# A change to a kernel

A Trainium2 kernel in raw Bass. Each change is traced through the code before it is run; then its result is given, and at the end why.

## The inputs

From the reference program:

~~~python
kernel_name = 'mk_vit_tower_d2_tok_img256_r4_cf2a62'
~~~

The reference program's inputs, by name, type and shape:

~~~text
x: float32 [4, 64, 64, 64]
L0_tok_qkv_w: float32 [192, 64]
L0_tok_qkv_b: float32 [192]
L0_tok_proj_w: float32 [64, 64]
L0_tok_proj_b: float32 [64]
L0_attn_W_qkv: float32 [192, 64]
L0_attn_W_proj: float32 [64, 64]
L0_attn_b_proj: float32 [64]
L0_attn_temperature: float32 [1]
L0_ffn_route_id: int32 [64]
L0_ffn_Wi: float32 [128, 64]
L0_ffn_bi: float32 [128]
L0_ffn_Wr: float32 [2, 16, 128, 128]
L0_ffn_br: float32 [2, 16, 128]
L0_ffn_Ws: float32 [2, 1, 128, 128]
L0_ffn_bs: float32 [2, 1, 128]
L0_ffn_Wo: float32 [64, 128]
L0_ffn_bo: float32 [64]
L1_attn_Wqkv: float32 [64, 192]
L1_attn_bqkv: float32 [192]
L1_ffn_weight: float32 [1, 8, 64, 64]
L1_ffn_proj_w: float32 [8, 64]
L1_ffn_proj_b: float32 [8]
L1_ffn_scale: float32 [1, 1, 64]
~~~

## The kernel

This version passes the check below. Parts that the changes do not touch are left out, as marked.

~~~python
from contextlib import ExitStack
import numpy as np
import concourse.bass as bass
from concourse import mybir
F32 = mybir.dt.float32
BF16 = mybir.dt.bfloat16
I32 = mybir.dt.int32
ALU = mybir.AluOpType
ACT = mybir.ActivationFunctionType
AX = mybir.AxisListType
P = 128
B, H, W, C = 4, 64, 64, 64
NH, HD = 8, 8
TOK = B * H * W
TILES = TOK // P
WIN = 8
QP = 4
NQ = QP * QP
HALF = 3
KS = QP + 2 * HALF
NKL = KS * KS
NKT = WIN * WIN
PW = W + 2 * HALF
# ... lines 24 to 26 left out
TINY = 2.0 ** -126
HID, NEXP, NLAY = 128, 16, 2
NG = 8
EPS = 1e-5
ALPHA = 0.99
STRIPS = H // QP
# ... lines 33 to 35 left out
def shape_tables():
# ... lines 37 to 46 left out
    cos, sin = np.cos(ang), np.sin(ang) * np.where(d % 2 == 0, -1.0, 1.0)[:, None]
# ... lines 48 to 54 left out
    row = np.arange(P)
# ... lines 56 to 81 left out
    t["decay_q"] = np.tile((ALPHA ** (i + 1) / np.sqrt(C))[None, :], (P, 2)).astype(np.float32)
    keep = (np.arange(TOK // 256) % STRIPS != STRIPS - 1).astype(np.float32)
# ... lines 84 to 86 left out
    spread = np.zeros((P, 4, P), np.float32)
# ... lines 88 to 93 left out
def build(nc, a, out):
    ctx = ExitStack()
    with ctx:
        def sb(name, shape, dt=F32):
            return ctx.enter_context(nc.sbuf_tensor(name, shape, dt))
        def sem(name):
            return ctx.enter_context(nc.semaphore(name))
        bank = {n: ctx.enter_context(nc.psum_tensor("ps_" + n, [P, 512], F32)) for n in ("T", "J1", "AV", "OT")}
# ... lines 102 to 105 left out
        ident = sb("ident", [P, P])
        cos, sin = sb("cos", [P, 512]), sb("sin", [P, 512])
        q_mask, ones_h = sb("q_mask", [P, NH]), sb("ones_h", [P, 4, 32])
        q_rows = sb("q_rows", [P, P])
        decay, decay_q, decay_k = sb("decay", [P, P]), sb("decay_q", [P, 256]), sb("decay_k", [P, 1])
        w_qk, w_qk_swap, w_v1, w_p1 = sb("w_qk", [P, 128]), sb("w_qk_swap", [P, 128]), sb("w_v1", [P, C]), sb("w_p1", [P, C])
        w_p1_rows, b_v1, bias1 = sb("w_p1_rows", [P, 2, C]), sb("b_v1", [P, P]), sb("bias1", [P, C])
        key_shift, head_row = sb("key_shift", [P, P]), sb("head_row", [P, 2])
        top_rows, ones_32 = sb("top_rows", [P, 8, C]), sb("ones_32", [P, 2, 32])
        w_kq2, w_v2, w_p2, bias2 = sb("w_kq2", [P, P]), sb("w_v2", [P, C]), sb("w_p2", [P, 4, C]), sb("bias2", [P, C])
        temp = sb("temp", [P, 1])
        w_i, b_i = sb("w_i", [P, HID]), sb("b_i", [P, 1])
        experts = sb("experts", [P, NLAY, NEXP + 1, HID + 1])
        shared = sb("shared", [P, NLAY, HID + 1])
        w_o, b_o = sb("w_o", [P, C]), sb("b_o", [P, C])
        w_qT, w_kT, w_qk3, w_v3 = sb("w_qT", [P, P]), sb("w_kT", [P, P]), sb("w_qk3", [P, P]), sb("w_v3", [P, C])
        w_gate, b_gate = sb("w_gate", [P, P]), sb("b_gate", [P, 1])
        w_parts, lane_mask = sb("w_parts", [P, 16, 2, 4, 32], BF16), sb("lane_mask", [P, 4])
        spread_f, spread = sb("spread_f", [P, 4 * P]), sb("spread", [P, 4 * P], BF16)
        lane_sum_f, lane_sum = sb("lane_sum_f", [P, 32]), sb("lane_sum", [P, 2, 32], BF16)
        w_scale = sb("w_scale", [P, C])
        route_i, route_f, route_ok, route_x = sb("route_i", [1, 64], I32), sb("route_f", [1, 64]), sb("route_ok", [1, 64]), sb("route_x", [1, 64], I32)
        minus_half = sb("minus_half", [P, 4])
        zeros = sb("zeros", [C, HALF * PW])
        xin = sb("xin", [P, 4, C])
        xT = sb("xT", [P, 512])
        t_cos, t_sin, rot = sb("t_cos", [P, 512]), sb("t_sin", [P, 512]), sb("rot", [P, 2, 512])
        prob1, rec1, aT1 = sb("prob1", [P, 4, 512]), sb("rec1", [P, 256]), sb("aT1", [P, 512])
        top1, top1_T = sb("top1", [P, 4, 32]), sb("top1_T", [P, P], BF16)
        tile_a, tile_b = sb("tile_a", [P, 2, 1024]), sb("tile_b", [P, 2, 1024])
        q_block, v_patch = tile_a, tile_b[0:NKL, :, :].rearrange("k a (p c) -> k a p c", c=C)
        key_st, key_patch, key_rows = sb("key_st", [P, KS * PW]), sb("key_patch", [P, 2, 8 * NKL]), sb("key_rows", [P, 2, 8 * NKL])
        q_st = sb("q_st", [P, P])
        m_sb, mT = sb("m_sb", [P, P]), sb("mT", [P, 2, P], BF16)
        rec2 = sb("rec2", [P, P])
        rstd_warm = sb("table_warm", [P, 1])
        xn = sb("xn", [P, 4, C])
        xnp = sb("xnp", [P, 2, 512])
        kpad, q_sb, v_sb = sb("kpad", [C, 2, WIN * PW]), sb("q_sb", [P, 2, 512]), sb("v_sb", [P, 2, 4, C])
# ... lines 145 to 148 left out
        xn_fg, xn_r = sb("xn_fg", [P, 2, P]), sb("xn_r", [P, 2, P])
        keep = sb("keep", [P, 2, NSTRIP])
        hidT = sb("hidT", [P, 3, 256])
        w_exp = sb("w_exp", [P, NLAY, HID + 1])
        ud3, kd3, v3, sd3 = sb("ud3", [P, 256]), sb("kd3", [P, 2, P]), sb("v3", [P, 2, C]), sb("sd3", [P, 2, P])
        state = sb("state", [P, 4, C])
# ... lines 155 to 157 left out
        x_parts = [tile_a[:, :, :].rearrange("p a n -> p (a n)").bitcast(BF16), tile_b[:, :, :].rearrange("p a n -> p (a n)").bitcast(BF16)]
        PARTS = 96
        w_bin, w_rest = key_patch[0:PARTS, :, :].rearrange("p a n -> p (a n)")[:, 0:1024], key_rows[0:PARTS, :, :].rearrange("p a n -> p (a n)")[:, 0:1024]
        w_high, w_mid, w_sel = rot[0:PARTS, 0, :].bitcast(BF16), rot[0:PARTS, 1, :].bitcast(BF16), q_sb[0:PARTS, 0, :].bitcast(BF16)
        ysum, yo = sb("ysum", [P, 256]), sb("yo", [P, 2, C])
        k_d = nc.dram_tensor("k_d", (B, C, PW * PW), F32, kind="Internal").ap()
        v_d = nc.dram_tensor("v_d", (B, PW * PW, C), F32, kind="Internal").ap()
        q_d = nc.dram_tensor("q_d", (NSTRIP, P, P), F32, kind="Internal").ap()
# ... lines 166 to 171 stand in the diff
        s_parts = sem("gate_weights_split")
        s_placed = sem("gate_weights_placed")
        s_gate_w = sem("gate_weights_in")
        s_clear = sem("gate_rows_cleared")
        s_bias = sem("window_bias")
        def named(prefix, *names):
            return {n: sem(prefix + "_" + n) for n in names}
        def times(count, most=None):
            if isinstance(count, int):
                return max(min(count, most) if most else count, 0) + 1
            return count + 1
        s_settled = sem("settled")
        def settle(eng):
            eng.sem_inc(s_settled, 1)
        T1 = named("tok", "x_in", "xT_ps", "xT_sb", "qk_ps", "rope_mul", "rope", "k_ps", "k_sb", "v_ps", "v_sb", "max_ps", "max_done", "top_ps", "top_sb",
                   "scores", "exp_done", "av_done", "rec_done", "attn_out", "proj", "h_done")
        T2 = named("loc", "q_in", "k_in", "edge_in0", "edge_in1", "v_in0", "v_in1", "q_block", "k_patch", "max_ps", "max_done", "maxT", "negmax",
                   "scores", "exp_done", "av_done", "rec_done", "attn_out", "proj", "h_done")
        L = named("pre", "stats", "mv", "veps", "rstd", "xn", "xT_ps", "xT_sb", "kq_ps", "v_ps", "k_sb", "q_sb", "v_sb", "stored0", "stored1",
                  "padded", "biased")
        FF = named("ffn", "stats", "mv", "veps", "rstd", "xn", "xT_ps", "xT_sb", "w_in", "hid_ps", "hid_sb", "biased", "out_ps", "h_done")
        RT = named("ret", "stats", "mv", "veps", "rstd", "xn", "xT_ps", "xT_sb", "uv_ps", "ud", "v", "kd", "s_ps", "sd", "state", "out_ps", "h_done")
        BN = named("bin", "stats", "mv", "veps", "rstd", "xn", "xs", "g_ps", "gates", "x_ps", "xg", "x_in", "w_ps", "sign", "clip",
                   "y_part", "ysum", "y_ps", "y", "stored")
# ... lines 196 to 232 left out
        def pairs(eng, part, end=1):
            part(0, 0)
            part(0, 1)
            with eng.Fori(1, NT // 2 - end) as j:
                part(j, 0)
                part(j, 1)
            for j in range(NT // 2 - end, NT // 2):
# ... lines 240 to 243 left out
        def before(j, par):
            return (j, 0) if par == 1 else (j - 1, 1)
        NT = TOK // 512
        NS = TOK // 256
# ... lines 248 to 278 stand in the diff
                    sp.dma_start(v_d[b, at:at + HALF * PW, :].rearrange("n c -> (n c)").rearrange("(p n) -> p n", p=C), zeros[:, :]).then_inc(L["padded"], 16)
                inner = v_d[b, HALF * PW:(PW - HALF) * PW, :].rearrange("(r w) c -> r w c", w=PW)
                for at in (0, PW - HALF):
                    sp.dma_start(inner[:, at:at + HALF, :], zeros[:, 0:HALF * C].rearrange("r (w c) -> r w c", c=C)).then_inc(L["padded"], 16)
            def store_rows(b, w, par):
# ... lines 284 to 286 left out
                sp.dma_start(k_d[bass.ds(b, 1), :, bass.ds((w * WIN + HALF) * PW, WIN * PW)].rearrange("a c n -> (a c) n"),
                             kpad[:, par, :]).then_inc(L["stored%d" % par], 16)
                sp.wait_ge(L["q_sb"], times((i + 1) * 2))
                settle(sp)
                sp.dma_start(q_d[bass.ds(i * 2, 2), :, :].rearrange("t (x c) n -> c (t x) n", c=C),
# ... lines 292 to 294 left out
                for y in range(2):
                    dst = v_d[bass.ds(b, 1), bass.ds((w * WIN + HALF + y) * PW, 7 * PW), :].rearrange("a n c -> (a n) c")
# ... lines 297 to 306 left out
            def strip_in(b, s, par):
# ... lines 308 to 310 left out
                for x in range(2):
                    n = KS * PW - 32 * x
                    sp.dma_start(key_st[rows_of(x), 0:n], k_d[bass.ds(b, 1), :, bass.ds(s * (QP * PW) + 32 * x, n)].rearrange("a c n -> (a c) n")).then_inc(T2["k_in"], 16)
                sp.wait_ge(T2["q_block"], times(i))
                settle(sp)
                sp.dma_start(q_st[:, :], q_d[bass.ds(i, 1), :, :].rearrange("a r n -> (a r) n")).then_inc(T2["q_in"], 16)
                sp.wait_ge(T2["scores"], credited((i - 1) * 2))
                settle(sp)
                sp.dma_start(key_rows[EDGE[0]:C + EDGE[1] + 1, par, :], a["edge"][bass.ds(s, 1), :, :].rearrange("a x n -> (a x) n")).then_inc(T2["edge_in%d" % par], 16)
                sp.wait_ge(T2["av_done"], credited((i - 1) * 2))
                settle(sp)
                for r in range(KS):
                    src = v_d[bass.ds(b, 1), bass.ds((s * QP + r) * PW, PW), :].rearrange("a n c -> (a n) c")
                    sp.dma_start(v_patch[r * KS:(r + 1) * KS, par, :, :], bass.AP(src.tensor, src.offset, [[C, KS], [QP * C, 16], [1, C]])).then_inc(T2["v_in%d" % par], 16)
            with sp.Fori(0, B) as b:
                with sp.Fori(0, STRIPS // 2) as pair:
# ... lines 327 to 333 stand in the diff
                e = sp.value_load(route_x[0:1, bass.ds(i, 1)], min_val=0, max_val=NEXP)
                sp.dma_start(w_exp[:, :, :], experts[:, :, bass.ds(e, 1), :].rearrange("p l a n -> p l (a n)")).then_inc(FF["w_in"], 16)
            def store(i):
                sp.wait_ge(BN["y"], times(i + 1))
                settle(sp)
                sp.dma_start(o_v[:, bass.ds(i * 2, 2), :], yo[:, :, :]).then_inc(BN["stored"], 16)
            def spread_in(g, par):
                sp.wait_ge(BN["xg"], times(g + 1))
                sp.wait_ge(BN["w_ps"], times((g - 1) * 8))
                for part in range(3):
                    for n in range(4):
                        sp.dma_start(x_parts[par][32 * part:32 * (part + 1), 1024 * n:1024 * (n + 1)], xg[32 * n:32 * (n + 1), :]).then_inc(BN["x_in"], 16)
            def strips(j, par):
                if not isinstance(j, int) or j < NS:
# ... lines 348 to 352 left out
                    spread_in(g, par)
            sp.wait_ge(T2["h_done"], times(NS))
            sp.dma_start(w_bin, a["w_bin"]).then_inc(s_gate_w, 16)
            staggered(sp, strips)
# ... lines 357 to 374 stand in the diff
            def inv_std(name, q, i):
                _, _, veps, rstd = ln_sb[name]
                gp.wait_ge(q["veps"], times(i + 1))
                gp.tensor_tensor(rstd[:, :], veps[:, :], minus_half[:, 0:veps.shape[1]], ALU.pow).then_inc(q["rstd"], 1)
            with gp.Fori(0, NT) as i:
                inv_std("pre", L, i)
                gp.wait_ge(L["xn"], times((i + 1) * 4))
                settle(gp)
                gp.tensor_tensor(h[:, bass.ds(i * 4, 4), :], h[:, bass.ds(i * 4, 4), :],
                                 bias2[:, :].rearrange("p (a c) -> p a c", a=1).broadcast_to((P, 4, C)), ALU.add).then_inc(L["biased"], 1)
            gp.wait_ge(T1["scores"], times(NT * 2))
            def strip_patches(i, par):
                gp.wait_ge(T2["q_in"], times((i + 1) * 16))
                gp.wait_ge(T2["scores"], credited((i - 1) * 2))
# ... lines 389 to 404 left out
            def strips(j, par):
# ... lines 406 to 408 left out
                if e is not None:
                    inv_std("ffn", FF, e)
                    gp.wait_ge(FF["xn"], times((e + 1) * 2))
                    settle(gp)
                    gp.tensor_tensor(h[:, bass.ds(e * 2, 2), :], h[:, bass.ds(e * 2, 2), :],
                                     b_o[:, :].rearrange("p (a c) -> p a c", a=1).broadcast_to((P, 2, C)), ALU.add).then_inc(FF["biased"], 1)
                if f is not None:
                    inv_std("ret", RT, f)
            staggered(gp, strips)
        @block.tensor
        def _(pe):
            def turn(src, width, n, q, k):
                settle(pe)
                for t in range(n):
                    mm = pe.transpose(bank["T"][0:width, t * P:(t + 1) * P], src(t), ident[:, :])
# ... lines 424 to 433 stand in the diff
                pe.wait_ge(T1["x_in"], times((i + 1) * 16))
                pe.wait_ge(T1["rope_mul"], times((i - 1) * 2 + 1))
                pe.wait_ge(T1["v_sb"], times(i * 4))
                turn(lambda t: xin[:, t, :], C, 4, T1, "xT_ps")
            def tok_qk(i):
# ... lines 439 to 442 left out
                pe.matmul(bank["T"][:, :], w_qk[:, :], xT[:, :], start=True, stop=True)
                pe.matmul(bank["J1"][:, :], w_qk_swap[:, :], xT[:, :], start=True, stop=True).then_inc(T1["qk_ps"], 1)
            def tok_keys(i, par):
                pe.wait_ge(T1["rope"], times(i + 1))
                settle(pe)
                pe.matmul(bank["J1"][:, :], key_shift[:, :], rot[:, par, :], start=True, stop=True).then_inc(T1["k_ps"], 1)
# ... lines 449 to 518 left out
            def tok(j, par):
# ... lines 520 to 529 left out
                if not last or i + 1 < NT:
# ... lines 531 to 533 left out
                if not last or i + 2 < NT:
                    tok_qk(i + 2)
            tok_turn(0)
            tok_qk(0)
            tok_keys(0, 0)
            tok_v(0)
            tok_turn(1)
            tok_max(0, 0)
# ... lines 542 to 547 stand in the diff
                turn(lambda t: xn[:, t, :], C, 4, L, "xT_ps")
            def pre(j, par):
                i = j * 2 + par
                if not isinstance(i, int) or i + 1 < NT:
                    pre_turn(i + 1)
# ... lines 553 to 556 left out
                pe.matmul(bank["J1"][:, :], w_kq2[:, :], xnp[:, par, :], start=True, stop=True).then_inc(L["kq_ps"], 1)
# ... lines 558 to 601 left out
            def values(j, par, g):
                i = j * 2 + par
                if g == 0:
                    pe.wait_ge(T2["v_in%d" % par], times((j + 1) * 16 * KS))
                    pe.wait_ge(T2["attn_out"], times(i))
                pe.wait_ge(T2["exp_done"], times(i * 4 + 2 * g + 2))
                settle(pe)
                sums = bank["OT"][:, 0:P].rearrange("m (r p c) -> m p r c", r=QP, c=QP)
                attn = bank["AV"][:, :].rearrange("m (a r p c) -> m p a r c", a=4, r=QP, c=QP)
                for hd in range(4):
                    for x in range(2):
                        for e in range(2):
                            m = slice(32 * (2 * x + e), 32 * (2 * x + e + 1))
                            at = prob1[0:NKL, 2 * g + x, :].rearrange("k (p h r c) -> k h p r c", p=4, h=NH, r=QP)[:, 4 * e + hd, :, :, :]
                            pe.matmul(sums[m, 4 * g:4 * g + 4, :, :], ones_h[0:NKL, hd, :], at, start=hd == 0, stop=hd == 3)
                for u in range(4):
                    for x in range(2):
                        for e in range(2):
                            m = slice(32 * (2 * x + e), 32 * (2 * x + e + 1))
                            at = prob1[0:NKL, 2 * g + x, u * P + C * e:u * P + C * (e + 1)].rearrange("k (a r c) -> k a r c", a=4, r=QP)
                            mm = pe.matmul(attn[m, 4 * g + u, :, :, :], v_patch[:, par, 8 * x + 4 * g + u, 32 * e:32 * (e + 1)], at, start=True, stop=True)
                mm.then_inc(T2["av_done"], 1)
# ... lines 624 to 639 left out
            def strip(j, par):
                i = j * 2 + par
                first, last = isinstance(i, int) and i == 0, isinstance(i, int) and i == NS - 1
# ... lines 643 to 648 left out
                values(j, par, 0)
                if not last:
                    peak(*after(j, par), 1)
                values(j, par, 1)
                if not last:
# ... lines 654 to 660 stand in the diff
                def weights(k, half, d):
                    settle(pe)
                    for oh in range(2):
                        for a in range(2):
                            at = (2 * (k % 2) + a) * 4 + k // 2
                            mm = pe.matmul(d[:, a * 512 + oh * 256:a * 512 + (oh + 1) * 256], w_parts[:, at, oh, :, :].rearrange("r i o -> r (i o)"),
# ... lines 667 to 713 left out
                if r is not None:
# ... lines 715 to 719 left out
                    mm.then_inc(RT["xT_ps"], 1)
                if p is not None:
                    pe.wait_ge(BN["ysum"], times(p + 1))
                    pe.wait_ge(BN["y"], times(p))
                    pe.wait_ge(FF["xT_sb"], times(turns))
# ... lines 725 to 727 left out
                    for t in range(2):
                        mm = pe.matmul(bank["T"][:, 256 + t * C:256 + (t + 1) * C], ysum[:, t * P:(t + 1) * P], w_scale[:, :], start=True, stop=True)
                    mm.then_inc(BN["y_ps"], 1)
                if f is not None:
                    pe.wait_ge(FF["w_in"], times((f + 1) * 16))
                    pe.wait_ge(FF["hid_sb"], times(f * 3 + 1))
                    settle(pe)
                    pe.matmul(bank["J1"][:, 0:256], w_exp[:, 0, 0:HID], hidT[:, 0, :], start=True, stop=True).then_inc(FF["hid_ps"], 1)
                if q is not None:
                    signed(q, 2)
# ... lines 738 to 743 stand in the diff
                    for t in range(2):
                        mm = pe.matmul(bank["OT"][:, 256 + t * C:256 + (t + 1) * C], xrT[:, t * P:(t + 1) * P], w_v3[:, :], start=True, stop=True)
                    mm.then_inc(RT["uv_ps"], 1)
                if g is not None:
                    pe.wait_ge(FF["xT_sb"], times(turns))
# ... lines 749 to 752 left out
                    pe.matmul(bank["T"][:, 0:256], w_gate[:, :], xfgT[:, :], start=True, stop=True).then_inc(BN["g_ps"], 1)
# ... lines 754 to 757 left out
                if f is not None:
                    pe.wait_ge(FF["hid_sb"], times(f * 3 + 2))
                    settle(pe)
                    pe.matmul(bank["J1"][:, 0:256], w_exp[:, 1, 0:HID], hidT[:, 1, :], start=True, stop=True).then_inc(FF["hid_ps"], 1)
                if g is not None:
# ... lines 763 to 768 stand in the diff
                    mm.then_inc(BN["x_ps"], 1)
                if q is not None:
                    reduce(q, 4)
                if r is not None:
                    pe.wait_ge(RT["ud"], times(r + 1))
                    pe.wait_ge(RT["v"], times(r + 1))
                    pe.wait_ge(RT["kd"], times((r + 1) * 2))
# ... lines 776 to 778 left out
                    for t in range(2):
                        mm = pe.matmul(bank["OT"][:, 384 + t * C:384 + (t + 1) * C], kd3[:, t, :], v3[:, t, :], start=True, stop=True)
                    mm.then_inc(RT["s_ps"], 1)
                if f is not None:
                    pe.wait_ge(FF["hid_sb"], times(f * 3 + 3))
# ... lines 784 to 795 left out
                if r is not None:
                    pe.wait_ge(RT["sd"], times(r + 1))
                    pe.wait_ge(RT["state"], times((r + 1) * 2))
                    settle(pe)
                    for t in range(2):
                        pe.matmul(bank["OT"][:, 256 + t * C:256 + (t + 1) * C], sd3[:, t, :], v3[:, t, :], start=True, stop=False)
                        mm = pe.matmul(bank["OT"][:, 256 + t * C:256 + (t + 1) * C], ud3[:, t * P:(t + 1) * P], state[:, 2 * par + t, :], start=False, stop=True)
                    mm.then_inc(RT["out_ps"], 1)
                if n is not None:
                    if isinstance(n, int) and n == 0:
                        pe.wait_ge(s_placed, 13)
                        pe.wait_ge(s_clear, 2)
                    pe.wait_ge(BN["x_in"], times((n + 1) * 192))
                if q is not None:
                    signed(q, 6)
                if n is not None:
                    weights(0, 1 - par, ring(8, par))
                if q is not None:
                    reduce(q, 6)
# ... lines 815 to 822 stand in the diff
                act.activation(xT[0:C, :].rearrange("c (n r w) -> c n r w", n=8, r=WIN),
                               bank["T"][0:C, :].rearrange("c (r n w) -> c n r w", n=8, r=WIN), ACT.Copy).then_inc(T1["xT_sb"], 1)
            def tok_keys(i, par):
                act.wait_ge(T1["k_ps"], times(i + 1))
                for e in range(2):
                    act.activation(k_tok[par][:, e, :], bank["J1"][:, :], ACT.Copy, scale=head_row[:, e:e + 1]).then_inc(T1["k_sb"], 1)
            def tok_v(i, par):
                act.wait_ge(T1["v_ps"], times(i + 1))
                act.wait_ge(T1["av_done"], times(i - 1))
                for ab in range(2):
                    for e in range(2):
                        m = slice(C * ab, C * (ab + 1))
                        at = HD * (2 * e + ab)
                        act.activation(v_tok[par][m, :, 4 * e:4 * e + 4, at:at + HD],
                                       bank["T"][m, 0:256].rearrange("k (p h d) -> k p h d", p=4, d=HD)[:, :, 4 * e:4 * e + 4, :], ACT.Copy).then_inc(T1["v_sb"], 1)
            def tok(j, par):
# ... lines 839 to 846 left out
                if not last or i + 1 < NT:
                    tok_keys(i + 1, 1 - par)
                    tok_v(i + 1, 1 - par)
                if not last or i + 2 < NT:
                    tok_turned(i + 2)
            tok_turned(0)
            tok_keys(0, 0)
# ... lines 854 to 859 stand in the diff
                act.activation(xnp[0:C, par, :], bank["T"][0:C, :], ACT.Copy).then_inc(L["xT_sb"], 1)
            def pre(j, par):
                i = j * 2 + par
                if not isinstance(i, int) or i + 1 < NT:
# ... lines 864 to 866 left out
                act.activation(kpad[:, par, :].rearrange("c (r w) -> c r w", w=PW)[:, :, HALF:HALF + W],
# ... lines 868 to 930 left out
        def _(dve):
            def moments(name, q, i, src):
                stats, mv, veps, _ = ln_sb[name]
                n = stats.shape[1]
                for t in range(n):
                    dve.bn_stats(stats[:, t, :], src(t)).then_inc(q["stats"], 1)
# ... lines 937 to 941 left out
                dve.tensor_scalar(veps[:, :], mv[:, :, 1], EPS, None, ALU.add).then_inc(q["veps"], 1)
            def normalize(name, q, i, src, dst, turned, count):
                _, mv, _, rstd = ln_sb[name]
                dve.wait_ge(q["rstd"], times(i + 1))
                dve.wait_ge(turned, times(count))
                for t in range(mv.shape[1]):
                    s = src(t)
                    d = dst(t)
                    if len(d.shape) == 3:
                        s = s.rearrange("p (a c) -> p a c", a=1).broadcast_to((P, 2, C))
                    dve.tensor_scalar(d, s, mv[:, t, 0:1], rstd[:, t:t + 1], ALU.subtract, ALU.mult).then_inc(q["xn"], 1)
            def rows(t0, n):
# ... lines 954 to 982 stand in the diff
                dve.tensor_tensor(t_cos[:, :], bank["T"][:, :], cos[:, :], ALU.mult).then_inc(T1["rope_mul"], 1)
                dve.tensor_tensor(t_sin[:, :], bank["J1"][:, :], sin[:, :], ALU.mult).then_inc(T1["rope_mul"], 1)
                dve.wait_ge(T1["rope_mul"], times((i + 1) * 2))
                dve.wait_ge(T1["scores"], times((i - 1) * 2))
                dve.tensor_tensor(rot[:, par, :], t_cos[:, :], t_sin[:, :], ALU.add).then_inc(T1["rope"], 1)
            def tok_rows(i):
                dve.wait_ge(T1["proj"], times(i + 1))
                settle(dve)
                dve.tensor_tensor(rows(i * 4, 4), bank["OT"][:, 0:256].rearrange("p (t c) -> p t c", t=4),
                                  bias1[:, :].rearrange("p (a c) -> p a c", a=1).broadcast_to((P, 4, C)), ALU.add).then_inc(T1["h_done"], 1)
            def tok_normalize(i):
                dve.wait_ge(T1["av_done"], times(i + 1))
                dve.reciprocal(rec1[:, :], bank["AV"][:, 256:512]).then_inc(T1["rec_done"], 1)
# ... lines 996 to 1000 left out
            def tok_max(i):
                dve.wait_ge(T1["top_ps"], times(i))
                for j in range(4):
                    dve.wait_ge(T1["max_ps"], times(i * 2 + j // 2 + 1))
                    dve.tensor_reduce(top1[:, j, 0:NH], s_tok[j][:, :].rearrange("q (w k) -> q w k", k=NKT), AX.X, ALU.max).then_inc(T1["max_done"], 1)
            def tok(j, par):
                i = j * 2 + par
                last = isinstance(i, int)
                if not last or i + 1 < NT:
# ... lines 1010 to 1012 left out
                if not last or i + 2 < NT:
                    tok_rope(i + 2, par)
                tok_normalize(i)
            tok_rope(0, 0)
            tok_max(0)
# ... lines 1018 to 1023 stand in the diff
                i = j * 2 + par
                last = isinstance(i, int)
                if not last or i + 1 < NT:
                    pre_norm(i + 1)
                if not last or i + 2 < NT:
                    moments("pre", L, i + 2, row((i + 2) * 4))
                dve.wait_ge(L["kq_ps"], times(i + 1))
                dve.wait_ge(L["stored%d" % par], times(j * 64))
                for t in range(2):
                    dve.tensor_scalar(q_sb[C:P, par, t * 256:(t + 1) * 256].rearrange("c (p r w) -> c p r w", p=16, r=QP),
                                      bank["J1"][C:P, t * 256:(t + 1) * 256].rearrange("c (r p w) -> c p r w", p=16, r=QP),
                                      temp[C:P, :], float(HD ** -0.5), ALU.mult, ALU.mult).then_inc(L["q_sb"], 1)
            moments("pre", L, 0, row(0))
# ... lines 1037 to 1039 left out
            dve.wait_ge(L["biased"], times(NT))
# ... lines 1041 to 1051 left out
                dve.tensor_tensor(aT1[:, :].rearrange("m (a n) -> m a n", a=4), bank["AV"][:, :].rearrange("m (a n) -> m a n", a=4),
                                  rec2[:, :].rearrange("m (a n) -> m a n", a=1).broadcast_to((P, 4, P)), ALU.mult).then_inc(T2["attn_out"], 1)
            def residual(i):
                dve.wait_ge(T2["proj"], times(i + 1))
                dve.tensor_tensor(rows(i * 2, 2), bank["J1"][:, 0:128].rearrange("p (t c) -> p t c", t=2), rows(i * 2, 2), ALU.add).then_inc(T2["h_done"], 1)
# ... lines 1057 to 1059 left out
            def strip(j, par):
                i = j * 2 + par
                first, last = isinstance(i, int) and i == 0, isinstance(i, int) and i == NS - 1
# ... lines 1063 to 1067 left out
                weigh(i)
            strips_ahead(dve, front, strip)
            residual(NS - 1)
            dve.wait_ge(T2["h_done"], times(NS))
            def add_rows(i, ps, q):
# ... lines 1073 to 1078 stand in the diff
                    dve.tensor_tensor(w_rest, w_bin, w_high, ALU.subtract).then_inc(s_placed, 1)
                if j == 1:
                    dve.wait_ge(s_placed, 5)
                    dve.tensor_copy(w_mid, w_rest).then_inc(s_placed, 1)
                    dve.tensor_copy(w_sel[0:32, :], w_high[0:32, :]).then_inc(s_placed, 1)
                if j == 2:
                    dve.wait_ge(s_placed, 7)
                    dve.tensor_tensor(w_sel[64:96, :], w_rest[64:96, :], w_mid[64:96, :], ALU.subtract).then_inc(s_placed, 1)
                    dve.tensor_copy(w_sel[32:64, :], w_mid[32:64, :]).then_inc(s_placed, 1)
                if j == 3:
                    dve.wait_ge(s_placed, 9)
                if j in (3, 4):
                    for lane in (2 * j - 6, 2 * j - 5):
                        dve.tensor_scalar(w_parts[0:PARTS, :, :, lane, :], w_sel.rearrange("p (n h o) -> p n h o", n=16, h=2),
                                          lane_mask[0:PARTS, lane:lane + 1], None, ALU.mult).then_inc(s_placed, 1)
# ... lines 1094 to 1105 stand in the diff
                    dve.tensor_scalar(sgn[:, 1, :], unit(1, par)[:, :], -TINY, TINY, ALU.max, ALU.min).then_inc(BN["clip"], 1)
                if b is not None:
                    dve.wait_ge(RT["out_ps"], times(b + 1))
                    dve.tensor_tensor(rows(b * 2, 2), bank["OT"][:, 256:384].rearrange("p (t c) -> p t c", t=2), rows(b * 2, 2), ALU.add).then_inc(RT["h_done"], 1)
                    dve.wait_ge(RT["h_done"], times(b + 1))
                    settle(dve)
# ... lines 1112 to 1117 stand in the diff
                    dve.tensor_tensor(yo[:, :, :], bank["T"][:, 256:256 + 2 * C].rearrange("p (t c) -> p t c", t=2), rows(p * 2, 2), ALU.add).then_inc(BN["y"], 1)
                if e is not None:
                    normalize("ffn", FF, e, row(e * 2), lambda t: xn_fg[:, t, 0:C], FF["xT_ps"], turns)
                if b is not None:
                    normalize("bin", BN, b, row(b * 2), lambda t: xn_fg[:, t, C:P], FF["xT_ps"], turns)
                if r is not None:
                    dve.wait_ge(RT["uv_ps"], times(r + 1))
                    dve.tensor_tensor(ud3[:, :], bank["OT"][:, 0:256], decay_q[:, :], ALU.mult).then_inc(RT["ud"], 1)
                if g is not None:
                    dve.wait_ge(BN["g_ps"], times(g + 1))
                    dve.wait_ge(BN["xg"], times(g))
                    dve.tensor_scalar(gates[:, :], bank["T"][:, 0:256], b_gate[:, 0:1], 0.0, ALU.add, ALU.is_gt).then_inc(BN["gates"], 1)
                    dve.wait_ge(BN["x_ps"], times(g + 1))
                    dve.wait_ge(BN["gates"], times(g + 1))
                    dve.wait_ge(BN["x_in"], times(g * 192))
                    dve.tensor_tensor(xg[:, :].rearrange("r (n t) -> r n t", n=4), ring(5, par)[:, :].rearrange("r (n t) -> r n t", n=4),
                                      gates[:, :].rearrange("r (a t) -> r a t", a=1).broadcast_to((P, 4, 256)), ALU.mult).then_inc(BN["xg"], 1)
                if r is not None:
                    dve.wait_ge(RT["s_ps"], times(r + 1))
                    dve.wait_ge(RT["state"], times(r * 2))
                    dve.scalar_tensor_tensor(out=state[:, 2 * par + 1, :], in0=state[:, 2 * par, :], scalar=float(ALPHA ** P),
                                             in1=bank["OT"][:, 384:384 + C], op0=ALU.mult, op1=ALU.add).then_inc(RT["state"], 1)
                    dve.tensor_tensor(sd3[:, :, :], bank["OT"][:, 0:256].rearrange("p (t n) -> p t n", t=2),
                                      decay[:, :].rearrange("p (a n) -> p a n", a=1).broadcast_to((P, 2, P)), ALU.mult).then_inc(RT["sd"], 1)
                    dve.wait_ge(RT["state"], times(r * 2 + 1))
                    settle(dve)
                    dve.scalar_tensor_tensor(out=state[:, (2 * par + 2) % 4, :], in0=state[:, 2 * par + 1, :], scalar=keep[:, 1, bass.ds(r, 1)],
                                             in1=bank["OT"][:, 384 + C:512], op0=ALU.mult, op1=ALU.add).then_inc(RT["state"], 1)
                if f is not None:
                    dve.wait_ge(FF["out_ps"], times(f + 1))
                    dve.wait_ge(FF["biased"], times(f + 1))
                    settle(dve)
                    dve.tensor_tensor(rows(f * 2, 2), bank["J1"][:, 0:128].rearrange("p (t c) -> p t c", t=2), rows(f * 2, 2), ALU.add).then_inc(FF["h_done"], 1)
                    dve.wait_ge(FF["h_done"], times(f + 1))
                    settle(dve)
                    moments("ret", RT, f, row(f * 2))
# ... lines 1154 to 1160 stand in the diff
    return np.concatenate([w, b[None, :]], 0)
def kernel(x, L0_tok_qkv_w, L0_tok_qkv_b, L0_tok_proj_w, L0_tok_proj_b, L0_attn_W_qkv, L0_attn_W_proj, L0_attn_b_proj,
           L0_attn_temperature, L0_ffn_route_id, L0_ffn_Wi, L0_ffn_bi, L0_ffn_Wr, L0_ffn_br, L0_ffn_Ws, L0_ffn_bs, L0_ffn_Wo,
           L0_ffn_bo, L1_attn_Wqkv, L1_attn_bqkv, L1_ffn_weight, L1_ffn_proj_w, L1_ffn_proj_b, L1_ffn_scale):
    import concourse.bacc as _bacc
# ... lines 1166 to 1171 left out
    order = C * (use // 2) + (4 * (use % 2) + j) * HD + d
    arr["w_qk"] = _with_bias(w[order].T, b[order])
# ... lines 1174 to 1184 left out
    arr["w_p2"] = np.tile(np.where(part, n(L0_attn_W_proj).T[:, None, :], np.float32(0.0)), (2, 1, 1))
# ... lines 1186 to 1196 left out
    arr["w_gate"] = np.pad(np.tile(n(L1_ffn_proj_w).T, (1, P // NG)), ((C, 0), (0, 0)))
    arr["b_gate"] = np.tile(n(L1_ffn_proj_b), P // NG).reshape(P, 1)
# ... lines 1199 to 1214 left out
~~~

## The check

Each version is built for the chip and then run in the instruction-level simulator with its race detector on. The run must end, and the outputs must be finite and agree with the reference within bounds. A version can fail by a data race, a semaphore race, a deadlock, NaN or inf, wrong values, a read of memory that it has not written, or a refusal by the build. The simulator fills memory that was never written with NaN and refuses most reads of bytes that still belong to an earlier tile.

## Change 1, to the kernel above

~~~diff
--- before.py
+++ after.py
@@ -166,6 +166,9 @@
         x_v = a["x"].rearrange("b (t y) w c -> (y w) (b t) c", y=2)
         o_v = out.rearrange("b (t p) c -> p (b t) c", p=P)
         s_w = sem("weights_loaded")
+        s_later = sem("later_weights_loaded")
+        s_shared = sem("shared_expert_made")
+        s_qk = sem("query_key_product")
         s_const = sem("constants_made")
         s_prep = sem("experts_combined")
         s_route = sem("routes_ready")
@@ -248,31 +251,34 @@
         block = ctx.enter_context(nc.Block())
         @block.sync
         def _(sp):
-            loads = [(ident[:, :], a["ident"]), (cos[:, :], a["cos"]), (sin[:, :], a["sin"]), (q_mask[:, :], a["q_mask"]),
-                     (ones_h[:, :, :], a["ones_h"]), (q_rows[:, :], a["q_rows"]), (m_sb[:, :], a["m_init"]), (decay[:, :], a["decay"]),
-                     (decay_q[:, :], a["decay_q"]), (key_rows[:, 0, :], a["key_rows"]), (key_rows[:, 1, :], a["key_rows"]),
-                     (decay_k[:, :], a["decay_k"]), (w_qk[:, :], a["w_qk"]), (w_qk_swap[:, :], a["w_qk_swap"]), (w_v1[:, :], a["w_v1"]),
-                     (w_p1[:, :], a["w_p1"]), (w_p1_rows[:, :, :], a["w_p1_rows"]), (b_v1[:, :], a["b_v1"]), (top_rows[:, :, :], a["top_rows"]), (key_shift[:, :], a["key_shift"]), (head_row[:, :], a["head_row"]),
-                     (w_kq2[:, :], a["w_kq2"]), (w_v2[:, :], a["w_v2"]), (w_p2[:, :, :], a["w_p2"]), (bias2[:, :], a["b_p2"].broadcast_to((P, C))),
-                     (temp[:, :], a["temp"].broadcast_to((P, 1))), (w_i[:, :], a["w_i"]), (b_i[:, :], a["b_i"]),
-                     (shared[:, :, :], a["shared"]), (w_o[:, :], a["w_o"]), (b_o[:, :], a["b_o"].broadcast_to((P, C))),
-                     (w_qT[:, :], a["w_qT"]), (w_kT[:, :], a["w_kT"]), (w_v3[:, :], a["w_v3"]), (w_gate[:, :], a["w_gate"]), (b_gate[:, :], a["b_gate"]),
-                     (lane_mask[:, :], a["lane_mask"]), (spread_f[:, :], a["spread"]),
-                     (lane_sum_f[:, :], a["lane_sum"]), (w_scale[:, :], a["w_scale"]),
-                     (route_i[:, :], a["route"]), (keep[:, :, :], a["keep"]), (experts[:, :, 0:NEXP, :], a["experts"])]
-            for stage in (T1, T2, L, FF, RT, BN):
-                for signal in stage.values():
-                    sp.sem_inc(signal, 1)
-            for dst, src in loads:
-                sp.dma_start(dst, src).then_inc(s_w, 16)
-            assert len(loads) == NLOADS
+            loads = [(ident[:, :], a["ident"]), (cos[:, :], a["cos"]), (sin[:, :], a["sin"]), (w_qk[:, :], a["w_qk"]),
+                     (w_qk_swap[:, :], a["w_qk_swap"]), (w_v1[:, :], a["w_v1"]), (w_p1[:, :], a["w_p1"]), (w_p1_rows[:, :, :], a["w_p1_rows"]),
+                     (b_v1[:, :], a["b_v1"]), (top_rows[:, :, :], a["top_rows"]), (key_shift[:, :], a["key_shift"]), (head_row[:, :], a["head_row"])]
+            later = [(q_mask[:, :], a["q_mask"]), (ones_h[:, :, :], a["ones_h"]), (q_rows[:, :], a["q_rows"]), (m_sb[:, :], a["m_init"]),
+                     (decay[:, :], a["decay"]), (decay_q[:, :], a["decay_q"]), (key_rows[:, 0, :], a["key_rows"]),
+                     (key_rows[:, 1, :], a["key_rows"]), (decay_k[:, :], a["decay_k"]), (w_kq2[:, :], a["w_kq2"]), (w_v2[:, :], a["w_v2"]),
+                     (w_p2[:, :, :], a["w_p2"]), (bias2[:, :], a["b_p2"].broadcast_to((P, C))), (temp[:, :], a["temp"].broadcast_to((P, 1))),
+                     (w_i[:, :], a["w_i"]), (b_i[:, :], a["b_i"]), (shared[:, :, :], a["shared"]), (w_o[:, :], a["w_o"]),
+                     (b_o[:, :], a["b_o"].broadcast_to((P, C))), (w_qT[:, :], a["w_qT"]), (w_kT[:, :], a["w_kT"]), (w_v3[:, :], a["w_v3"]),
+                     (w_gate[:, :], a["w_gate"]), (b_gate[:, :], a["b_gate"]), (lane_mask[:, :], a["lane_mask"]), (spread_f[:, :], a["spread"]),
+                     (lane_sum_f[:, :], a["lane_sum"]), (w_scale[:, :], a["w_scale"]), (route_i[:, :], a["route"]), (keep[:, :, :], a["keep"]),
+                     (experts[:, :, 0:NEXP, :], a["experts"])]
+            assert len(loads) == NFIRST and len(later) == NLATER
             def x_in(i):
                 sp.wait_ge(T1["xT_ps"], times(i))
                 sp.dma_start(xin[:, :, :], x_v[:, bass.ds(i * 4, 4), :]).then_inc(T1["x_in"], 16)
+            for signal in T1.values():
+                sp.sem_inc(signal, 1)
+            x_in(0)
+            for dst, src in loads:
+                sp.dma_start(dst, src).then_inc(s_w, 16)
+            for n, (dst, src) in enumerate(later):
+                sp.dma_start(dst, src).then_inc(s_later, 16)
+                if n % 8 == 7 and n < 24:
+                    x_in(n // 8 + 1)
+            with sp.Fori(4, NT) as i:
+                x_in(i)
             sp.wait_ge(s_const, NCONST)
-            x_in(0)
-            with sp.Fori(1, NT) as i:
-                x_in(i)
             for b in range(B):
                 for at in (0, (PW - HALF) * PW):
                     sp.dma_start(k_d[b, :, at:at + HALF * PW], zeros[:, :]).then_inc(L["padded"], 16)
@@ -327,7 +333,7 @@
                     strip_in(b, pair * 2, 0)
                     strip_in(b, pair * 2 + 1, 1)
             sp.wait_ge(s_prep, 2)
-            sp.wait_ge(s_route, 4)
+            sp.wait_ge(s_route, 3)
             def weights_in(i):
                 sp.wait_ge(FF["hid_sb"], times(i * 3))
                 settle(sp)
@@ -357,18 +363,30 @@
             sp.wait_ge(BN["stored"], times(16 * NS))
         @block.gpsimd
         def _(gp):
-            fills = [(xT[:, :], 0.0), (xnp[:, :, :], 0.0), (xT[C:C + 1, :], 1.0),
-                     (xn_fg[:, :, :], 0.0), (xn_r[:, :, :], 0.0), (xn_r[:, :, C:C + 1], 1.0), (kd3[:, :, :], 0.0), (minus_half[:, :], -0.5), (zeros[:, :], 0.0),
-                     (kpad[:, :, :], 0.0), (tile_b[:, :, :], 0.0), (state[:, :, :], 0.0),
-                     (w_parts[:, :, :, :, :], 0.0), (experts[:, :, NEXP:NEXP + 1, :], 0.0),
-                     (top1[:, :, :], 0.0), (ones_32[:, :, :], 0.0), (ones_32[0:C, 0, 0:HD], 1.0), (ones_32[C:P, 0, HD:2 * HD], 1.0),
-                     (ones_32[0:C, 1, 2 * HD:3 * HD], 1.0), (ones_32[C:P, 1, 3 * HD:4 * HD], 1.0)]
+            fills = [(xT[:, :], 0.0), (xT[C:C + 1, :], 1.0), (tile_b[:, :, :], 0.0), (top1[:, :, :], 0.0), (ones_32[:, :, :], 0.0),
+                     (ones_32[0:C, 0, 0:HD], 1.0), (ones_32[C:P, 0, HD:2 * HD], 1.0), (ones_32[0:C, 1, 2 * HD:3 * HD], 1.0),
+                     (ones_32[C:P, 1, 3 * HD:4 * HD], 1.0), (experts[:, :, NEXP:NEXP + 1, :], 0.0), (xnp[:, :, :], 0.0), (xn_fg[:, :, :], 0.0),
+                     (xn_r[:, :, :], 0.0), (xn_r[:, :, C:C + 1], 1.0), (kd3[:, :, :], 0.0), (minus_half[:, :], -0.5), (zeros[:, :], 0.0),
+                     (kpad[:, :, :], 0.0), (state[:, :, :], 0.0), (w_parts[:, :, :, :, :], 0.0)]
             assert len(fills) == NCONST
+            for stage in (T2, L):
+                for signal in stage.values():
+                    gp.sem_inc(signal, 1)
             for n, (dst, value) in enumerate(fills):
                 if n:
                     gp.wait_ge(s_const, n)
                 gp.memset(dst, value).then_inc(s_const, 1)
             gp.wait_ge(s_const, NCONST)
+            gp.wait_ge(s_later, 16 * NLATER)
+            gp.tensor_tensor(shared[:, :, 0:HID], shared[:, :, 0:HID],
+                             ident[:, :].rearrange("p (a n) -> p a n", a=1).broadcast_to((P, NLAY, P)), ALU.add).then_inc(s_shared, 1)
+            gp.wait_ge(s_shared, 1)
+            for l in range(NLAY):
+                if l:
+                    gp.wait_ge(s_prep, l)
+                gp.tensor_tensor(experts[:, l, :, :], experts[:, l, :, :],
+                                 shared[:, l, :].rearrange("p (a n) -> p a n", a=1).broadcast_to((P, NEXP + 1, HID + 1)), ALU.add).then_inc(s_prep, 1)
+            gp.wait_ge(s_prep, NLAY)
             def patches(buf):
                 v = buf[:, :]
                 return bass.AP(v.tensor, v.offset, [list(v.ap[0]), [QP, 8], [PW, KS], [1, KS]])
@@ -424,10 +442,11 @@
                 mm.then_inc(q[k], 1)
             pe.sem_inc(T2["scores"], CREDIT)
             pe.sem_inc(T2["av_done"], CREDIT)
-            pe.wait_ge(s_w, 16 * NLOADS)
-            pe.wait_ge(s_const, NCONST)
-            pe.wait_ge(s_prep, 2)
-            pe.matmul(bank["AV"][:, C:C + P], w_qT[:, :], w_kT[:, :], start=True, stop=True)
+            for stage in (FF, RT, BN):
+                for signal in stage.values():
+                    pe.sem_inc(signal, 1)
+            pe.wait_ge(s_w, 16 * NFIRST)
+            pe.wait_ge(s_const, NFIRST_CONST)
             pe.matmul(bank["AV"][:, 0:C], b_v1[:, :], w_p1[:, :], start=True, stop=True).then_inc(s_bias, 1)
             pe.wait_ge(s_bias, 2)
             def tok_turn(i):
@@ -542,6 +561,8 @@
             tok_qk(1)
             pairs(pe, tok)
             tok_project(NT - 1)
+            pe.wait_ge(s_later, 16 * NLATER)
+            pe.wait_ge(s_const, NCONST)
             def pre_turn(i):
                 pe.wait_ge(L["xn"], times((i + 1) * 4))
                 pe.wait_ge(L["xT_sb"], times(i))
@@ -654,7 +675,7 @@
                     turn_maxima(i + 1)
             strips_ahead(pe, front, strip)
             project(NS - 1)
-            pe.wait_ge(s_placed, 3)
+            pe.matmul(bank["AV"][:, C:C + P], w_qT[:, :], w_kT[:, :], start=True, stop=True).then_inc(s_qk, 1)
             def strips(j, par):
                 f, r, g, n, q, p = (inside(j - k) for k in (1, 2, 4, 5, 6, 7))
                 turns = min(max(j, 0), NSTRIP + 3) if isinstance(j, int) else j
@@ -738,6 +759,8 @@
                     weights(4, par, unit(4, par))
                     reduce(q, 2)
                 if r is not None:
+                    if isinstance(r, int) and r == 0:
+                        pe.wait_ge(s_qk, 2)
                     pe.wait_ge(RT["xT_sb"], times(r + 1))
                     settle(pe)
                     pe.matmul(bank["OT"][:, 0:256], w_qk3[:, :], xrT[:, :], start=True, stop=True)
@@ -763,6 +786,8 @@
                     if q is not None:
                         signed(q, 4)
                     pe.wait_ge(BN["xs"], times(g + 1))
+                    if isinstance(g, int) and g == 0:
+                        pe.wait_ge(s_placed, 3)
                     settle(pe)
                     for m in range(4):
                         mm = pe.matmul(ring(5, par)[:, m * 256:(m + 1) * 256], spread[:, m * P:(m + 1) * P], xs[:, :], start=True, stop=True)
@@ -815,8 +840,8 @@
             staggered(pe, strips)
         @block.scalar
         def _(act):
-            act.wait_ge(s_w, 16 * NLOADS)
-            act.wait_ge(s_const, NCONST)
+            act.wait_ge(s_w, 16 * NFIRST)
+            act.wait_ge(s_const, NFIRST_CONST)
             act.activation(rstd_warm[:, :], ident[:, 0:1], ACT.Exp)
             def tok_turned(i):
                 act.wait_ge(T1["xT_ps"], times(i + 1))
@@ -854,6 +879,8 @@
             tok_v(0, 0)
             tok_turned(1)
             pairs(act, tok)
+            act.wait_ge(s_later, 16 * NLATER)
+            act.wait_ge(s_const, NCONST)
             def pre_turned(i, par):
                 act.wait_ge(L["xT_ps"], times(i + 1))
                 act.wait_ge(L["v_ps"], times(i - 1))
@@ -954,29 +981,22 @@
                 return h[:, bass.ds(t0, n), :]
             def row(t0):
                 return lambda t: h[:, bass.ds(t0 + t, 1), :].rearrange("p a c -> p (a c)")
-            dve.wait_ge(s_w, 16 * NLOADS)
-            dve.wait_ge(s_const, NCONST)
-            dve.tensor_copy(route_f[:, :], route_i[:, :]).then_inc(s_parts, 1)
-            dve.tensor_tensor(shared[:, :, 0:HID], shared[:, :, 0:HID],
-                              ident[:, :].rearrange("p (a n) -> p a n", a=1).broadcast_to((P, NLAY, P)), ALU.add).then_inc(s_route, 1)
-            dve.wait_ge(s_route, 1)
-            for l in range(NLAY):
-                dve.tensor_tensor(experts[:, l, :, :], experts[:, l, :, :],
-                                  shared[:, l, :].rearrange("p (a n) -> p a n", a=1).broadcast_to((P, NEXP + 1, HID + 1)), ALU.add).then_inc(s_prep, 1)
-            dve.tensor_scalar(route_ok[:, :], route_i[:, :], 0.0, None, ALU.is_ge).then_inc(s_route, 1)
-            dve.wait_ge(s_route, 2)
-            dve.scalar_tensor_tensor(out=route_ok[:, :], in0=route_i[:, :], scalar=float(NEXP), in1=route_ok[:, :], op0=ALU.is_lt, op1=ALU.mult).then_inc(s_route, 1)
-            dve.wait_ge(s_route, 3)
-            dve.scalar_tensor_tensor(out=route_f[:, :], in0=route_i[:, :], scalar=-float(NEXP), in1=route_ok[:, :], op0=ALU.add, op1=ALU.mult).then_inc(s_parts, 1)
-            dve.wait_ge(s_parts, 2)
-            dve.tensor_scalar(route_x[:, :], route_f[:, :], float(NEXP), None, ALU.add).then_inc(s_route, 1)
-            dve.tensor_copy(spread[:, :], spread_f[:, :]).then_inc(s_placed, 1)
-            dve.tensor_copy(lane_sum[:, 0, :], lane_sum_f[:, :]).then_inc(s_placed, 1)
-            dve.tensor_scalar(lane_sum[:, 1, :], lane_sum_f[:, :], 1.0 / TINY, None, ALU.mult).then_inc(s_placed, 1)
+            dve.wait_ge(s_w, 16 * NFIRST)
+            dve.wait_ge(s_const, NFIRST_CONST)
             dve.wait_ge(s_bias, 1)
-            dve.tensor_copy(w_qk3[:, :], bank["AV"][:, C:C + P])
             dve.tensor_copy(bias1[:, :], bank["AV"][:, 0:C]).then_inc(s_bias, 1)
             dve.wait_ge(s_bias, 2)
+            def routes():
+                dve.wait_ge(s_later, 16 * NLATER)
+                dve.wait_ge(s_const, NCONST)
+                dve.tensor_copy(route_f[:, :], route_i[:, :]).then_inc(s_parts, 1)
+                dve.tensor_scalar(route_ok[:, :], route_i[:, :], 0.0, None, ALU.is_ge).then_inc(s_route, 1)
+                dve.wait_ge(s_route, 1)
+                dve.scalar_tensor_tensor(out=route_ok[:, :], in0=route_i[:, :], scalar=float(NEXP), in1=route_ok[:, :], op0=ALU.is_lt, op1=ALU.mult).then_inc(s_route, 1)
+                dve.wait_ge(s_route, 2)
+                dve.scalar_tensor_tensor(out=route_f[:, :], in0=route_i[:, :], scalar=-float(NEXP), in1=route_ok[:, :], op0=ALU.add, op1=ALU.mult).then_inc(s_parts, 1)
+                dve.wait_ge(s_parts, 2)
+                dve.tensor_scalar(route_x[:, :], route_f[:, :], float(NEXP), None, ALU.add).then_inc(s_route, 1)
             def tok_rope(i, par):
                 dve.wait_ge(T1["qk_ps"], times(i + 1))
                 dve.wait_ge(T1["rope"], times(i))
@@ -1018,6 +1038,7 @@
             tok_rope(1, 1)
             pairs(dve, tok)
             tok_rows(NT - 1)
+            routes()
             def pre_norm(i):
                 normalize("pre", L, i, row(i * 4), lambda t: xn[:, t, :], L["xT_ps"], i)
             def pre(j, par):
@@ -1073,6 +1094,11 @@
                 dve.tensor_tensor(rows(i * 2, 2), bank[ps][:, 0:128].rearrange("p (t c) -> p t c", t=2), rows(i * 2, 2), ALU.add).then_inc(q["h_done"], 1)
             def gate_weights(j):
                 if j == 0:
+                    dve.tensor_copy(spread[:, :], spread_f[:, :]).then_inc(s_placed, 1)
+                    dve.tensor_copy(lane_sum[:, 0, :], lane_sum_f[:, :]).then_inc(s_placed, 1)
+                    dve.tensor_scalar(lane_sum[:, 1, :], lane_sum_f[:, :], 1.0 / TINY, None, ALU.mult).then_inc(s_placed, 1)
+                    dve.wait_ge(s_qk, 1)
+                    dve.tensor_copy(w_qk3[:, :], bank["AV"][:, C:C + P]).then_inc(s_qk, 1)
                     dve.wait_ge(s_gate_w, 16)
                     dve.tensor_copy(w_high, w_bin).then_inc(s_placed, 1)
                     dve.wait_ge(s_placed, 4)
@@ -1094,12 +1120,6 @@
             def strips(j, par):
                 e, f, r, b, g, q, p = (inside(j - k) for k in (0, 1, 2, 3, 4, 6, 7))
                 turns = min(max(j, 0), NSTRIP + 3) if isinstance(j, int) else j
-                if r is not None:
-                    normalize("ret", RT, r, row(r * 2), lambda t: xn_r[:, t, 0:C], RT["xT_ps"], r)
-                    dve.wait_ge(RT["s_ps"], times(r))
-                    dve.wait_ge(RT["xn"], times((r + 1) * 2))
-                    dve.tensor_scalar(kd3[:, 0, 0:C + 1], xn_r[:, 0, 0:C + 1], decay_k[:, :], None, ALU.mult).then_inc(RT["kd"], 1)
-                    dve.tensor_scalar(kd3[:, 1, 0:C + 1], xn_r[:, 1, 0:C + 1], decay_k[:, :], keep[:, 0, bass.ds(r, 1)], ALU.mult, ALU.mult).then_inc(RT["kd"], 1)
                 if q is not None:
                     dve.wait_ge(BN["w_ps"], times(q * 8 + 2))
                     dve.wait_ge(BN["y_part"], times(q * 8 - 2))
@@ -1112,6 +1132,12 @@
                     moments("bin", BN, b, row(b * 2))
                 if e is not None:
                     moments("ffn", FF, e, row(e * 2))
+                if r is not None:
+                    normalize("ret", RT, r, row(r * 2), lambda t: xn_r[:, t, 0:C], RT["xT_ps"], r)
+                    dve.wait_ge(RT["s_ps"], times(r))
+                    dve.wait_ge(RT["xn"], times((r + 1) * 2))
+                    dve.tensor_scalar(kd3[:, 0, 0:C + 1], xn_r[:, 0, 0:C + 1], decay_k[:, :], None, ALU.mult).then_inc(RT["kd"], 1)
+                    dve.tensor_scalar(kd3[:, 1, 0:C + 1], xn_r[:, 1, 0:C + 1], decay_k[:, :], keep[:, 0, bass.ds(r, 1)], ALU.mult, ALU.mult).then_inc(RT["kd"], 1)
                 if p is not None:
                     dve.wait_ge(BN["y_ps"], times(p + 1))
                     dve.wait_ge(BN["stored"], times(p * 16))
@@ -1154,7 +1180,7 @@
                 if isinstance(j, int):
                     gate_weights(j)
             staggered(dve, strips)
-NLOADS = 43
+NFIRST, NLATER, NFIRST_CONST = 12, 31, 9
 NSTRIP = TOK // 256
 NCONST = 20
 def _with_bias(w, b):
~~~

### Trace

1. The diff, in order.
- Semaphores `s_later`, `s_shared` and `s_qk` are new.
- sp: 43 loads split into `loads` (`s_w`) and `later` (`s_later`). Only T1 gets its +1 here. `x_in(0)` goes first and `x_in(1..3)` sit among the later loads. The wait on `s_const` comes after all `x_in`. The `s_route` target goes from 4 to 3.
- gp: fills reordered, +1 to T2 and L, and the `shared`/`experts` additions arrive from dve.
- pe: +1 to FF, RT and BN; smaller start waits; full waits after T1. The `w_qT`/`w_kT` product moves to after `project(NS - 1)`, and `s_qk` and `s_placed` are waited on at first use.
- act: smaller start waits, then full ones after T1.
- dve: `routes()` runs after T1, the `spread`, `lane_sum` and `w_qk3` work moves into `gate_weights(0)`, and the `r` block moves below the moments.
- Constants: 12, 31 and 9.

2. Counts. `loads` runs ident, cos, sin, w_qk, w_qk_swap, w_v1, w_p1, w_p1_rows, b_v1, top_rows, key_shift, head_row: 12. `later` has 4, 7, 11, 14, 18, 22, 26, 30 entries at successive points, and `experts` makes 31. The sum is 43, as before. Fills: nine up to the last `ones_32` piece, then experts, xnp, xn_fg, xn_r, xn_r, kd3, minus_half, zeros, kpad, state, w_parts: 20. Both asserts hold.

3. Can a +1 now meet a wait unordered? T1: sp does its `sem_inc` before any `s_w` load, and pe, act and dve wait for `s_w` 192. T2 and L: gp increments before its first memset, and the others wait for `s_const` 9. sp reaches its first L or T2 use after `sp.wait_ge(s_const, NCONST)`. FF, RT and BN: pe increments before its first matmul. dve and act touch them only in `strips`, after many pe signals. gp first passes `T1["scores"]`, and sp passes `T1["xT_ps"]`, both raised by pe. The pe `CREDIT` on `T2["scores"]` and the gp +1 commute, and each waiter follows both. Closed.

4. Can sp block in the load loop? `x_in(0)` waits for 1, which is its own increment. At n=7, `x_in(1)` waits for `xT_ps` 2, so pe must transpose tile 0. That needs `s_w` 192 (already issued), `s_const` 9 (gp alone), `x_in` 17 and `s_bias` 2, where dve waits on the same small counts. At n=15 and 23 tiles 1 and 2 must be turned. The visible T1 stages need dve, act and pe, none of which waits for `s_later` before its T1 ends. gp waits for `s_later` early, but no visible T1 wait names a gp signal. After n=30 `Fori(4, NT)` covers 4 to 31, so tiles 0 to 31 are each loaded once. No cycle.

5. Does T1 read something from `later`? Visible T1 operands are ident, cos, sin, w_qk, w_qk_swap, key_shift, head_row and bias1 (from b_v1, w_p1). `ones_h` is read in `values`, a T2 function. Lines 449 to 518 are left out, so `q_mask` and `q_rows` cannot be checked there. The visible operands are all in the first group.

6. Fills for T1: xT and its ones row, tile_b, top1 and ones_32 are the first nine. The definitions of `k_tok` and `v_tok` are left out. A `v_tok[par]` of 4 × 8 × 32 = 1024 columns has the size of `tile_b[:, par, :]`, which is in the early group; whether they share memory is not printed. xnp, kpad, xn_r and kd3 are named only from L onward, and pe, act and dve wait for 20 there.

7. gp reads `ident`, which belongs to `s_w`, yet gp waits only for `s_later`. Is that a race? The later loads from n=8 are issued after sp has seen `xT_ps` 2. pe raised that after `pe.wait_ge(s_w, 16 * NFIRST)`. `s_later` 496 needs every later load, so it follows the landing of `ident`. The order is transitive and holds on every schedule.

8. gp arithmetic. `shared` is updated in place, `s_shared` is waited on, then `experts` layer 0 and layer 1. The zero row NEXP comes from the fills, before `gp.wait_ge(s_const, NCONST)`. The Trainium skill (GPSIMD Engine Reference) says a Pool instruction reading partitions another core wrote needs a wait. Here each lane reads its own partition and a wait stands anyway. All operands are in SBUF, so the ban on PSUM is kept. sp waits for `s_prep` 2 before reading `experts`.

9. Routes. `s_route` runs 1 (is_ge), 2 (is_lt), 3 (route_x), with waits for 1 and 2 between. `s_parts` 2 stands before `route_x`. sp waits for 3 before `value_load`. `route_i` is covered by `s_later`. Counts agree.

10. `key_rows` is a later load and edge rows are then written over part of it by sp. sp reaches `strip_in` after L stores that wait on `L["q_sb"]`, raised by dve after `routes()` waited for `s_later`. Ordered. `bias2` on gp is covered by its own `s_later` wait, and `temp` on dve by that in `routes()`.

11. AV bank. The product writes `bank["AV"][:, C:C + P]` after `project(NS - 1)`. The last dve read of AV is the multiplication that writes `aT1` and raises `T2["attn_out"]`. The body of `project` is left out, but it is what consumes `aT1`. dve then waits for `s_qk` 1, copies to `w_qk3`, and raises 2. pe waits for 2 at `r == 0`, j=2, before the `w_qk3` matmul. Could pe overwrite AV first? At j=0 and 1 the visible strip work uses T and J1. From j=2 pe needs `RT["xn"]`, raised by dve after strip 0 and thus after the copy was issued on its in-order queue. `reduce` begins at j=6, past the `s_qk` wait. Closed as far as the lines show.

12. `s_placed`. In `gate_weights(0)` spread and the two lane_sum parts give 1, 2, 3 and w_high gives 4, followed by the unchanged wait for 4. pe waits for 3 at `g == 0` (j=4), before `spread` is read. `lane_sum` serves `reduce` from j=6, past the wait for 13 at j=5. Those strips have integer j, because the existing `n == 0` test needs j=5 peeled.

13. The moved `r` block. dve strip j now waits for `w_ps` q*8+2 and `RT["out_ps"]` of b before it supplies `RT["xn"]`. Does pe wait for that `xn` before issuing them? `out_ps` of b=j-3 comes from pe strip j-1. After the RT transposes pe shows `signed(q, 2)`, with no earlier `signed` call in the printed lines between. Units 0 and 1, hence `weights(1, ...)`, therefore appear to lie before the `r` transposes, in left-out lines. The `rstd` for r=j-2 comes from gp strip j-1, which needs nothing of dve strip j. No cycle is seen.

14. Hazards of that move: `xn_r` still waits for `RT["xT_ps"]`, and kd3 for `RT["s_ps"]` and `RT["xn"]`. `moments("ret", ...)`, which overwrites the ret mean, still comes later in the strip. The moments in between use the other stages' statistics.

15. Weighing. Every printed producer reaches its first consumer. The riskiest new access is gp's read of `ident`, closed by `sp.wait_ge(T1["xT_ps"], times(i))` in `x_in(1)` before the later loads finish being issued. What remains is in left-out lines: T1 operands and the pe order in the strips. A pass is the forecast.

Verdict before the run: it passes the check (chance of passing: 82 in 100).

### Result

The version passed the check. It also gave the right result on a Trainium2 chip.

## Why change 1 passed

A near version failed with a semaphore race:

~~~text
SemaphoreRace: DVE (I-7541) waits for semaphore $153 pre_stats >= 2, which can be met by Pool (I-1173) (incremented it to 1), DVE (I-7536) (incremented it to 2) and also by DVE (I-7536) (incremented it to 2), DVE (I-7537) (incremented it to 3), DVE (I-7538) (incremented it to 4), DVE (I-7539) (incremented it to 5): on hardware the wait may pass after either.
~~~

From that version to this one:

~~~diff
--- before.py
+++ after.py
@@ -370,4 +370,7 @@
                      (kpad[:, :, :], 0.0), (state[:, :, :], 0.0), (w_parts[:, :, :, :, :], 0.0)]
             assert len(fills) == NCONST
+            for stage in (T2, L):
+                for signal in stage.values():
+                    gp.sem_inc(signal, 1)
             for n, (dst, value) in enumerate(fills):
                 if n:
@@ -375,7 +378,4 @@
                 gp.memset(dst, value).then_inc(s_const, 1)
             gp.wait_ge(s_const, NCONST)
-            for stage in (T2, L):
-                for signal in stage.values():
-                    gp.sem_inc(signal, 1)
             gp.wait_ge(s_later, 16 * NLATER)
             gp.tensor_tensor(shared[:, :, 0:HID], shared[:, :, 0:HID],
~~~

The easiest place to break was the +1 that `times` counts on in every T2 and L semaphore, since it now comes from gp rather than sp. In this version gp runs `gp.sem_inc(signal, 1)` for T2 and L before its first memset. Every later `s_const` increment therefore follows those +1s. pe, act and dve take `s_const` to at least `NFIRST_CONST` (9), and sp to `NCONST`, before their first L or T2 use in the printed lines, apart from pe's two `CREDIT` increments, which only add to `T2["scores"]` and `T2["av_done"]`.

The near version put the same loop after gp's own `gp.wait_ge(s_const, NCONST)`. By then gp had already given away `s_const` 20. `routes()` waits for `s_const` 20 and `s_later` 496, and neither says that gp has reached its `sem_inc` loop. dve could go on to `moments("pre", L, 0, row(0))`.

The message names exactly that: DVE I-7541 waits for `pre_stats` >= 2, with Pool I-1173 as the +1 and DVE I-7536 to I-7539 as the `bn_stats` increments, unordered with it. The deciding rule is the race detector's, taken from the message: a wait is refused when an increment that it did not count, ordered neither after the wait nor after the increments that it counted, can stand in for one of those, so that the wait can be met by one set of increments and also by another. The lines and the message fit.

The trace in hindsight. The forecast was right. Step 3 decided it: "gp increments before its first memset, and the others wait for `s_const` 9" is the order that the near version lacked. Recounted: 12 + 31 loads make 43, 9 + 11 fills make 20, and 16 × 31 is 496. Step 7, on `ident`, is sound but was called the riskiest access, whereas the near version broke at the +1. Steps 5, 6, 11 and 13 rested partly on left-out lines: the T1 operands, the body of `project` and the pe order before the `r` transposes. The simulator pass settles those doubts for the checker, and the stated chip result adds one right result on the chip.

To carry over. When a semaphore's initial increment moves to another engine, check that it stands before the signal by which each waiter is released, not merely near it: an increment placed after that signal is not ordered by it before anything that the released engine does.
